# A change to a kernel

A Trainium2 kernel in Tile. Each change is traced through the code before it is run; then its result is given, and at the end why.

## The inputs

From the reference program:

~~~python
kernel_name = 'mk_adaln_ffn_d2_seqx_r4_fc2c5a'
~~~

The reference program's inputs, by name, type and shape:

~~~text
x: float32 [128, 64, 256]
cond_1024: float32 [128, 256]
L0_cond_W: float32 [256, 512]
L0_cond_b: float32 [256]
L0_cond_alpha: float32 [256]
L0_ffn_clip_x: float32 [1]
L0_ffn_clip_down: float32 [1]
L0_ffn_w_gate: float32 [704, 256]
L0_ffn_w_up: float32 [704, 256]
L0_ffn_w_down: float32 [256, 704]
L1_cond_w_q: float32 [256, 256]
L1_cond_b_q: float32 [256]
L1_cond_w_k: float32 [256, 256]
L1_cond_b_k: float32 [256]
L1_cond_w_v: float32 [256, 256]
L1_cond_b_v: float32 [256]
L1_cond_w_o: float32 [256, 256]
L1_cond_b_o: float32 [256]
L1_cond_w_f1: float32 [256, 1024]
L1_cond_b_f1: float32 [1024]
L1_cond_w_f2: float32 [1024, 256]
L1_cond_b_f2: float32 [256]
L1_cond_w_ada: float32 [256, 1536]
L1_cond_b_ada: float32 [1536]
L1_ffn_weight: float32 [256, 256]
L1_ffn_bias: float32 [256]
~~~

## The kernel

This version passes the check below. Parts that the changes do not touch are left out, as marked.

~~~python
import math
from contextlib import ExitStack, nullcontext
import numpy as np
import concourse.bass as bass
import concourse.tile as tile
from concourse import mybir
from concourse.masks import make_identity
from concourse._compat import with_exitstack
F32 = mybir.dt.float32
F32R = mybir.dt.float32r
BF16 = mybir.dt.bfloat16
I8 = mybir.dt.int8
F8 = mybir.dt.float8e4
AF = mybir.ActivationFunctionType
ALU = mybir.AluOpType
AX = mybir.AxisListType
PSUM = bass.MemoryType.PSUM
DRAM = bass.MemoryType.DRAM
P = 128
B, T, D = 128, 64, 256
NT = B * T
NTILE = NT // P
IF = 704
FF = 1024
H, HD = 16, 16
HV = HD + 1
QMAX = 127.0
EPS = 1e-7
EPS2 = EPS * EPS
TINY = 1e-15
ARTANH = (1.0 / 7.0, 1.0 / 5.0, 1.0 / 3.0)
TANH = (-17.0 / 315.0, 2.0 / 15.0, -1.0 / 3.0)
MAX_T = float(np.float32(1.0 - 1e-5))
R = 0.5 * math.log((1.0 + MAX_T) / (1.0 - MAX_T))
MAGIC = 12582912.0
GN = 4 * P
NG = NT // GN
AR = 8
TS = 4
CFG = {'rnd': 'S', 'ef': 8, 'fill': {'x1a': 'V', 'mod0': 'V'}, 'hold': [3, 0], 'mk': 2, 'raw': 1, 'mv': 6, 'xs': 3, 'la': 3, 'sb': 7, 'qks': 'GGGG', 'deq': 'VV', 'first': 1000, 'hb': 2, 'q_h': 'P', 'q_x1': 'P', 'q_xr': 'P', 'q_ot': 'P', 'q_out': 'P', 'q_ada': 'P', 'room': [[0.3, 0.3, 0.55], [0.5, 0.4, 0.2]], 'qv': 64, 'p1': 'GVGVGVGV', 'x1': 3, 'u1': 16, 'u2': 6, 'qkv': 2, 'sq': 1, 'uT1': 2, 'uT2': 2, 'qM': 2, 'kT': 2, 'e': 4, 'oT': 1, 'yT': 1, 'hq': 2, 'hl': 2, 'xr': 1, 'ot': 2, 'ada00': 2, 'ada02': 2, 'ada10': 2, 'ada12': 4, 'dn': 1, 'qk': 2, 'sc': 2, 'ao': 1, 'ml': 1, 'fp': 1, 'mod0': 'GGGV', 'mod1': 'VVVV', 'sqm0': 'SSSS', 'sqm1': 'SSSS', 'su0': 'VVVV', 'su1': 'VGVG', 'q8': 'GGGGGG', 'hqc': 'SSSVVV', 'qm': 'SSSS', 'x1a': 'GV', 'gate0': 'GGGG', 'gate1': 'GGGG', 'yb': 'GG', 'va': 'GGGG', 'sqt': 'SSSS', 'sqg': 'SSSS', 'sqo': 'SSVS', 'f2e': 'SSSS', 'early': 0, 'q8f': 'VVVVVV', 'hqf': 'SSSVVV', 'fl': 1, 'un': 2, 'jsu': 1, 'LA': 5, 'LM': 3, 'tl': 6, 'ord': 1, 'xt': 3, 'q_xt': 'P'}
GT = 4
NGR = NTILE // GT
LA, LM = CFG["LA"], CFG["LM"]
def _beta(a, b):
    return math.exp(math.lgamma(a) + math.lgamma(b) - math.lgamma(a + b))
RATIO = _beta(HD / 2, 0.5) / _beta(D / 2, 0.5)
def bc_in(ap, n):
    return ap.unsqueeze(2).broadcast_to((ap.shape[0], ap.shape[1], n))
def bc_out(ap, n):
    return ap.unsqueeze(1).broadcast_to((ap.shape[0], n, ap.shape[1]))
@with_exitstack
def tile_kernel(ctx, tc, a, out):
    nc = tc.nc
    V, S, G_, PE = nc.vector, nc.scalar, nc.gpsimd, nc.tensor
    dma = nc.sync.dma_start
    x_tok = a["x"].rearrange("b t d -> (b t) d").rearrange("(n p) d -> p n d", p=P)
    out_tok = out.rearrange("b t d -> (b t) d").rearrange("(n p) d -> p n d", p=P)
    const = ctx.enter_context(tc.tile_pool(name="const", bufs=1))
    dram = ctx.enter_context(tc.tile_pool(name="dram", bufs=1, space=DRAM))
    ada_d = dram.tile([B, AR, 6 * D], F32, name="ada_d")
    h_d = dram.tile([NG, 5, P, GN], F32, name="h_d")
    hr_d = dram.tile([NG // 2, P, GN], F32, name="hr_d")
    x1_d = dram.tile([P, NTILE, D], F32, name="x1_d")
    ident = const.tile([P, P], F32, name="ident")
    make_identity(nc, ident)
    def turn(dst, src):
        PE.transpose(dst, src, ident[: src.shape[0], : src.shape[0]])
    ones = const.tile([P, P], F32, name="ones")
    V.memset(ones, 1.0)
    ones3 = const.tile([P, 3, P], BF16, name="ones3")
# ... lines 71 to 73 left out
    mhead = const.tile([P, 4], F32, name="mhead")
    V.tensor_reduce(mhead, ident.rearrange("p (j v d) -> p v j d", v=4, d=HD), AX.XY, ALU.add)
    wt = ctx.enter_context(tc.tile_pool(name="wt", bufs=1))
    wqkv = wt.tile([P, 2, 2, 3 * D], F32R, name="wqkv")
    wm = wt.tile([P, 2, 2, 2 * D], F32R, name="wm")
    wo = wt.tile([P, 2, D], F32, name="wo")
    wfT = wt.tile([P, 2, D], F32, name="wfT")
    wdT = wt.tile([P, 6, D], BF16, name="wdT")
    bo = wt.tile([P, D], F32, name="bo")
    bf2 = wt.tile([P, D], F32, name="bf2")
    bb2 = wt.tile([P, 1], F32, name="bb2")
    rows3 = wt.tile([P, 2 * D], BF16, name="rows3")
    V.memset(rows3, 0.0)
    sdh = wt.tile([P, D], F32, name="sdh")
    cu = wt.tile([P, 1], F32, name="cu")
    ep = ctx.enter_context(tc.tile_pool(name="ep", bufs=1))
    def split(dst, src):
        hi, lo = dst
        S.copy(hi, src)
        G_.tensor_tensor(lo, src, hi.bitcast(F32), ALU.subtract)
    def pmax(pool, ps, dst, src):
        pt = ps.tile([P, 512], F32, name="pt", tag="pt")
        turn(pt[:1, :P], src)
        m = pool.tile([1, 1], F32, name="pmx", tag="pmx", bufs=2)
        V.tensor_reduce(m, pt[:1, :P], AX.X, ALU.max)
        pt = ps.tile([P, 512], F32, name="pt", tag="pt")
        PE.matmul(pt[:, :1], lhsT=ones[:1, :], rhs=m, start=True, stop=True)
        V.tensor_copy(dst, pt[:, :1])
    with ExitStack() as l0:
        fpool = l0.enter_context(tc.tile_pool(name="ffn0", bufs=1, side="right"))
        wgT = fpool.tile([P, 2, IF], BF16, name="wgT")
        wuT = fpool.tile([P, 2, IF], BF16, name="wuT")
        s_g = fpool.tile([P, 6], F32, name="s_g")
        s_u = fpool.tile([P, 6], F32, name="s_u")
        sd_bc = fpool.tile([P, D], F32, name="sd_bc")
        sx = fpool.tile([P, 1], F32, name="sx")
        sig = fpool.tile([P, 2], F32, name="sig")
        sgx = fpool.tile([P, 6], F32, name="sgx")
        sux = fpool.tile([P, 6], F32, name="sux")
        am = fpool.tile([P, 6, NG], F32, name="am")
        am1 = fpool.tile([P, 2], F32, name="am1")
        hs_ = l0.enter_context(ExitStack())
        hpool = hs_.enter_context(tc.tile_pool(name="hs", bufs=1, side="right"))
        with ExitStack() as sc_:
            hsT = hpool.tile([P, 2, T, B], F32, name="hsT")
            hmax = hpool.tile([P, T], F32, name="hmax")
            setup = sc_.enter_context(tc.tile_pool(name="setup", bufs=1))
            wk = sc_.enter_context(tc.tile_pool(name="scan", bufs=3))
            ps_t = sc_.enter_context(tc.tile_pool(name="ps_t", bufs=3, space=PSUM))
            ps_z = sc_.enter_context(tc.tile_pool(name="ps_z", bufs=2, space=PSUM))
            WT = setup.tile([P, 4, D], F32, name="WT")
            dma(out=WT, in_=a["c_WT"].rearrange("(k p) n -> p k n", p=P))
            h0T = setup.tile([P, 2, B], F32, name="h0T")
            dma(out=h0T, in_=a["condT"].rearrange("(c p) b -> p c b", p=P))
            alpha = setup.tile([P, 2], F32, name="alpha")
            dma(out=alpha, in_=a["c_alphaT"])
            leak = setup.tile([P, 2], F32, name="leak")
            V.tensor_scalar(leak, alpha, -1.0, 1.0, ALU.mult, ALU.add)
            xT = a["xT"].rearrange("(c p) t b -> p c (t b)", p=P)
            xts = []
            def load_x(n):
                t = wk.tile([P, 2, TS * B], F32, name="xt", tag="xt", bufs=3)
                dma(out=t, in_=xT[:, :, n * TS * B : (n + 1) * TS * B])
                xts.append(t)
            load_x(0)
            def split3(src, n_, e):
                out = []
                for i in range(3):
                    part = setup.tile([n_, src.shape[1]], BF16, name=f"s3p{i}", tag=f"s3p{n_}{src.shape[1]}{i}")
                    e.tensor_copy(part, src)
                    if i < 2:
                        e.tensor_tensor(src, src, part, ALU.subtract)
                    out.append(part)
                return out
            gate3 = setup.tile([P, D], BF16, name="gate3")
            V.memset(gate3, 0.0)
            ones4 = setup.tile([P, TS * B], BF16, name="ones4")
            V.memset(ones4, 1.0)
            def to_rows3(parts, dst):
                for i, part in enumerate(parts):
                    for n in range(part.shape[0]):
                        r = n // 2 * 32 + i
                        dma(out=dst[r : r + 1, n % 2 * D : (n % 2 + 1) * D], in_=part[n : n + 1, :])
            cb = setup.tile([1, D], F32, name="cb")
            dma(out=cb, in_=a["c_b"].partition_broadcast(1))
            to_rows3(split3(cb, 1, V), gate3)
            load_x(1)
            def mx_scale(sc, rc, src):
                V.tensor_reduce(sc, src.rearrange("p (n k) -> p n k", k=32), AX.X, ALU.max,
                                apply_absolute_value=True)
                V.tensor_scalar(sc, sc, 1.0 / 7.5, 1e-30, ALU.mult, ALU.max)
                V.reciprocal(rc, sc)
            def mx_round(q8, t):
                V.tensor_scalar(q8, t, 2.0 ** -6, 2.0 ** -27, ALU.mult, ALU.subtract, saturate=False)
            def bank():
                return ps_t.tile([P, 512], F32, name="pt", tag="pt")
            def stage(shape, src):
                t = setup.tile(shape, F32, name="st", tag="stage", bufs=3)
                dma(out=t, in_=src)
                return t
            def stage2(shape, src):
                t = setup.tile(shape, F32, name="st2", tag="stage2", bufs=2)
                dma(out=t, in_=src)
                return t
            def quant_rows(w, scale):
                V.tensor_reduce(scale, w, AX.X, ALU.max, apply_absolute_value=True)
                V.tensor_scalar(scale, scale, 1.0 / QMAX, None, ALU.mult)
                inv = setup.tile([P, 1], F32, name="winv", tag="winv", bufs=4)
                V.reciprocal(inv, scale)
                G_.tensor_scalar(w, w, inv, MAGIC, ALU.mult, ALU.add)
                G_.tensor_scalar(w, w, -MAGIC, 1.0, ALU.add, ALU.mult)
            def pieces():
                clips = setup.tile([P, 2], F32, name="clips")
# ... lines 187 to 190 left out
                for w, sc, dst in ((a["w_gate"], s_g, wgT), (a["w_up"], s_u, wuT)):
                    wn = setup.tile([P, 6, D], F32, name="wn", tag="stage", bufs=3)
# ... lines 193 to 206 left out
                sd = setup.tile([P, 2], F32, name="sd")
# ... lines 208 to 223 left out
                for c in range(2):
                    diag = setup.tile([P, P], F32, name="diag", tag="diag", bufs=2)
# ... lines 226 to 232 left out
                r4 = setup.tile([4, D], F32, name="r4")
# ... lines 234 to 243 left out
                wsc = setup.tile([P, 2, 16], F32, name="wsc")
# ... lines 245 to 249 left out
                w8 = setup.tile([P, 2 * D], F8, name="w8")
# ... lines 251 to 261 left out
            def products():
                for w in range(2):
                    st = stage2([P, 2, 3 * D], a["w_ada"].rearrange("(c p) k -> p c k", p=P)[:, :, w * 3 * D : (w + 1) * 3 * D])
                    ba = setup.tile([P, 3 * D], F32, name="ba", tag="ba", bufs=2)
# ... lines 266 to 279 left out
                b1T = setup.tile([P, 8], F32, name="b1T")
# ... lines 281 to 283 left out
                r2 = setup.tile([1, 2 * D], F32, name="r2")
                for w, s_ in ((0, s1), (1, s2)):
# ... lines 286 to 291 left out
                    gst = setup.tile([P, 2, D], F32, name="gst", tag="gst", bufs=2)
# ... lines 293 to 308 left out
                bsq = setup.tile([P, 8], F32, name="bsq")
                bs1 = setup.tile([P, 1], F32, name="bs1")
# ... lines 311 to 316 left out
            for i in range(4):
                va = ep.tile([P, H, 2, HV], F32, name=f"va{i}", tag=f"va{i}", bufs=1)
# ... lines 319 to 324 left out
            def z_first(i):
                st = slice(i * B, (i + 1) * B)
                for c in range(2):
                    for k in range(2):
                        PE.matmul(pgs[0][c][:, st], lhsT=WT[:, 2 + k, c * P : (c + 1) * P], rhs=xts[0][:, k, st],
                                  start=(i == 0 and k == 0), stop=False, skip_group_check=True)
            def z_parts(n):
                pgs[n] = [ps_z.tile([P, TS * B], F32, name=f"pg{c}", tag=f"pg{c}") for c in range(2)]
                for c in range(2):
                    sl = slice(c * P, (c + 1) * P)
                    PE.matmul(pgs[n][c], lhsT=gate3[:, sl], rhs=ones4, start=True, stop=False)
                    for k in range(2):
                        PE.matmul(pgs[n][c], lhsT=WT[:, 2 + k, sl], rhs=xts[n][:, k, :],
                                  start=False, stop=(k == 1))
                        yield
            pgs[0] = [ps_z.tile([P, TS * B], F32, name=f"pg{c}", tag=f"pg{c}") for c in range(2)]
            z_first(0)
            for n in range(T // TS):
# ... lines 343 to 347 left out
                for i in range(TS):
# ... lines 349 to 360 left out
                    for c in range(2):
                        gate = wk.tile([P, B], F32, name="gate", tag=f"gate{c}", bufs=2)
                        S.activation(gate, pg[c][:, st], AF.Sigmoid)
                        with tc.issue_after(lv.ins) if c else nullcontext():
                            V.tensor_tensor(gate, gate, z[:, c, :], ALU.mult)
                        lv = V.scalar_tensor_tensor(gate, hp[:, c, :], leak[:, c : c + 1], gate, ALU.mult, ALU.add)
# ... lines 367 to 369 left out
                    with tc.issue_after(lv.ins), tc.issue_after(ls.ins), tc.issue_after(lp.ins):
# ... lines 371 to 374 left out
                        for q in range(2):
                            if t < CFG["hold"][q]:
                                continue
                            left[q] = [min(l, 0.0) + r for l, r in zip(left[q], CFG["room"][q])]
                            while min(left[q]) > 0:
                                cost = next(todo[q], None)
                                if cost is None:
                                    break
                                left[q] = [l - c for l, c in zip(left[q], cost)]
                for _ in ahead:
                    pass
# ... lines 386 to 388 left out
            hm = setup.tile([P, 2], F32, name="hm")
# ... lines 390 to 392 left out
            isx = hpool.tile([P, 1], F32, name="isx")
            V.reciprocal(isx, sx)
            V.tensor_scalar(sgx, s_g, sx, None, ALU.mult)
            V.tensor_scalar(sux, s_u, sx, None, ALU.mult)
        xpool = l0.enter_context(tc.tile_pool(name="xq", bufs=1))
        xqT = xpool.tile([P, 2, NT], BF16, name="xqT")
        fw = l0.enter_context(tc.tile_pool(name="fw", bufs=3))
        xp = hs_.enter_context(tc.tile_pool(name="xp", bufs=3))
        NBB = 8
        for b0 in range(0, B, NBB):
            for c in range(2):
                q8 = xp.tile([P, NBB, T], I8, name="q8", tag="q8")
                src = hsT[:, c, :, b0 : b0 + NBB].rearrange("p t b -> p b t")
                if b0 < CFG["qv"]:
                    V.tensor_scalar(q8, src, isx, None, ALU.mult)
                else:
                    G_.tensor_scalar(q8, src, isx, 0.0, ALU.mult, ALU.add)
                q8f = q8.rearrange("p b t -> p (b t)")
                dst = xqT[:, c, b0 * T : (b0 + NBB) * T]
                if c == 0:
                    V.tensor_copy(dst, q8f)
                else:
                    S.copy(dst, q8f)
        hs_.close()
        ps_a = l0.enter_context(tc.tile_pool(name="ps_a", bufs=3, space=PSUM))
        ps_t = l0.enter_context(tc.tile_pool(name="ps_t2", bufs=1, space=PSUM))
        cnt, silu = [0], []
        def h_chunk(pg, pu, j, at, dst):
            sil = fw.tile([P, GN], F32, name="sil", tag="sil")
            silu.append(S.activation(sil, pg, AF.Silu, scale=sgx[:, j : j + 1]))
            hv = fw.tile([P, GN], F32, name="hv", tag="hv", bufs=6)
            cnt[0] += 1
            if CFG["p1"][cnt[0] % 8] == "G":
                uv = fw.tile([P, GN], F32, name="uv", tag="uv")
                S.activation(uv, pu, AF.Copy, scale=sux[:, j : j + 1])
                G_.tensor_tensor(hv, uv, sil, ALU.mult)
            else:
                V.scalar_tensor_tensor(hv, pu, sux[:, j : j + 1], sil, ALU.mult, ALU.mult)
            V.tensor_reduce(am[:, j, at : at + 1], hv, AX.X, ALU.max, apply_absolute_value=True)
            dma(out=dst, in_=hv)
        V.memset(am, 0.0)
        for tb in range(NG):
            sl = slice(tb * GN, (tb + 1) * GN)
            for j in range(5):
                pg = ps_a.tile([P, GN], F32, name="pgate", tag="pgate")
                pu = ps_a.tile([P, GN], F32, name="pup", tag="pup")
                for ps, w in ((pg, wgT), (pu, wuT)):
                    for c in range(2):
                        PE.matmul(ps, lhsT=w[:, c, j * P : (j + 1) * P], rhs=xqT[:, c, sl],
                                  start=(c == 0), stop=(c == 1))
                h_chunk(pg, pu, j, tb, h_d[tb, j])
            if tb % 2:
                pg = ps_a.tile([P, GN], F32, name="pgate", tag="pgate")
                pu = ps_a.tile([P, GN], F32, name="pup", tag="pup")
                for ps, w in ((pg, wgT), (pu, wuT)):
                    for c in range(2):
                        for q in range(2):
                            s2 = slice((tb - 1 + q) * GN, (tb + q) * GN)
                            PE.matmul(ps[q * 64 : (q + 1) * 64], lhsT=w[:, c, 640:IF], rhs=xqT[:, c, s2],
                                      start=(c == 0), stop=(c == 1))
                h_chunk(pg, pu, 5, tb, hr_d[tb // 2])
        V.tensor_reduce(am1[:, 0:1], am, AX.XY, ALU.max)
        pmax(fpool, ps_t, am1[:, 1:2], am1[:, 0:1])
        sh = fpool.tile([P, 1], F32, name="sh")
        V.tensor_scalar(sh[:, 0:1], am1[:, 1:2], sig[:, 1:2], 1.0 / QMAX, ALU.mult, ALU.mult)
        V.reciprocal(cu, sh[:, 0:1])
        V.tensor_scalar(sdh, sd_bc, sh[:, 0:1], None, ALU.mult)
    fused(ctx, tc, a, out_tok, x_tok, locals())
def fused(ctx, tc, a, out_tok, x_tok, L):
    nc = tc.nc
    V, S, G_, PE = nc.vector, nc.scalar, nc.gpsimd, nc.tensor
    dma = nc.sync.dma_start
    with tc.issue_after(L["silu"][-1].ins):
        S.preload_act_table_set("natural_log_exp_and_others")
    wqkv, wm, wo, wfT, wdT = (L[k] for k in ("wqkv", "wm", "wo", "wfT", "wdT"))
    bo, bf2, bb2, rows3, sdh, cu = (L[k] for k in ("bo", "bf2", "bb2", "rows3", "sdh", "cu"))
    ones, ones3, mhead, turn = (L[k] for k in ("ones", "ones3", "mhead", "turn"))
    ada_d, h_d, hr_d, x1_d = (L[k] for k in ("ada_d", "h_d", "hr_d", "x1_d"))
    mx_scale, mx_round, ep, vas = (L[k] for k in ("mx_scale", "mx_round", "ep", "vas"))
    pl = ctx.enter_context(tc.tile_pool(name="fp", bufs=2))
    ps = ctx.enter_context(tc.tile_pool(name="fps", bufs=1, space=PSUM))
    one = ones[:, 0:1]
    len_pow = 4 * GT
    nhalf = ep.tile([P, len_pow], F32, name="nhalf", tag="nhalf", bufs=1)
    G_.memset(nhalf, -0.5)
    PASSES = ((0, 0), (1, 0), (0, 1))
    ENG = {"V": V, "G": G_, "S": S}
    Q = {"P": nc.sync, "S": S, "G": G_}
    def move(key, out, in_):
        Q[CFG["q_" + key]].dma_start(out=out, in_=in_)
    at = [0]
    def mk(name, n=2 * GT, bufs=CFG["mk"]):
        return pl.tile([P, n], F32, name=name, tag=name, bufs=bufs)
    class Pairs:
        def __init__(self, tag):
            self.t = [big(tag, [P, 2, D]) for _ in range(GT // 2)]
        def __getitem__(self, g):
            return self.t[g // 2][:, g % 2, :]
    def pick(key, g):
        es = CFG[key]
        if at[0] < CFG["ef"]:
            es = CFG["fill"].get(key, es)
        return es[g % len(es)]
    def bank(tag):
        return ps.tile([P, 512], F32, name=tag, tag=tag, bufs=CFG[tag])
    def big(tag, shape, dt=F32):
        return pl.tile(shape, dt, name=tag, tag=tag, bufs=CFG[tag])
    def square_sum(e, tag, src, acc):
        junk = pl.tile([P, D], BF16, name="junk", tag=f"junk{tag}{e}", bufs=1)
        if e == "S":
            S.activation(junk, src, AF.Square, accum_out=acc)
        else:
            V.scalar_tensor_tensor(junk, src, 1.0, src, ALU.mult, ALU.mult, accum_out=acc)
    def scale(e, dst, src, by):
        if e == "S":
            S.activation(dst, src, AF.Copy, scale=by)
        elif e == "V":
            V.tensor_scalar(dst, src, by, None, ALU.mult)
        else:
            G_.tensor_scalar(dst, src, by, 0.0, ALU.mult, ALU.add)
    def series(p, z, cs):
        V.scalar_tensor_tensor(p, z, cs[1] / cs[0], z, ALU.add, ALU.mult)
        V.scalar_tensor_tensor(p, p, cs[2] / cs[0], z, ALU.add, ALU.mult)
    def first(f):
        def g(*args, **kw):
            if not CFG["first"]:
                return f(*args, **kw)
            with tc.high_priority(offset=CFG["first"]):
                return f(*args, **kw)
        return g
    def rsqrt(dst, src, tag):
        if src.shape[1] <= len_pow:
            G_.tensor_tensor(dst, src, nhalf[:, : src.shape[1]], ALU.pow)
            return
        t = pl.tile(list(src.shape), F32, name="rs", tag=f"rs{tag}", bufs=1)
        S.activation(dst, src, AF.Ln)
        S.activation(dst, dst, AF.Exp, scale=-0.5)
        V.tensor_tensor(t, dst, dst, ALU.mult)
        V.scalar_tensor_tensor(t, t, -0.5, src, ALU.mult, ALU.mult)
        V.scalar_tensor_tensor(dst, t, 1.5, dst, ALU.add, ALU.mult)
    @first
    def radial(src, tag, scale=R, top=1.0, plus=None):
        q, t = mk(f"{tag}q", src.shape[1]), mk(f"{tag}r", src.shape[1])
        G_.tensor_scalar(q, src, 0.0 if plus is None else plus, EPS2, ALU.add, ALU.max)
        rsqrt(t, q, tag)
        G_.tensor_scalar(t, t, scale, top, ALU.mult, ALU.min)
        return t
    @first
    def ln_coeffs(mv, xs=None):
        k = lambda name, bufs=1: mk(f"{name}ln", bufs=bufs)
        m, v = mv[:, :, 0], mv[:, :, 1]
# ... lines 544 to 560 left out
        S.activation(l1, n_, AF.Ln, bias=one, scale=1.0)
        S.activation(l2, n_, AF.Ln, bias=one, scale=-1.0)
# ... lines 563 to 575 left out
    def stats(mv, xs, tag):
        bn = pl.tile([P, 6], F32, name="bn", tag=f"bn{tag}", bufs=2)
        V.bn_stats(bn, xs)
        V.bn_aggr(mv, bn)
    def load_ada(which, kind, n_, i):
        t = big(f"ada{which}{kind}", [P, n_, D])
        o = (3 * which + kind) * D
        rows = ada_d[2 * i : 2 * i + 2, :, o : o + n_ * D].rearrange("s r d -> (s r) d")
        move("ada", out=t, in_=rows.unsqueeze(1).broadcast_to((2 * AR, T // AR, n_ * D)))
        return t
    def modulate(src, nm, aa, which, i0, u, un):
        for g in range(GT):
            ss = load_ada(which, 0, 2, i0 + g)
            ug = u[g]
            if pick(f"mod{which}", g) == "G":
                G_.tensor_scalar(ug, src[g], nm[:, g : g + 1], aa[:, g : g + 1], ALU.add, ALU.mult)
                G_.tensor_tensor(ug, ug, ss[:, 1, :], ALU.mult)
                G_.tensor_tensor(ug, ug, ss[:, 0, :], ALU.add)
            else:
                V.scalar_tensor_tensor(ug, src[g], nm[:, g : g + 1], ss[:, 1, :], ALU.add, ALU.mult)
                V.scalar_tensor_tensor(ug, ug, aa[:, g : g + 1], ss[:, 0, :], ALU.mult, ALU.add)
            square_sum(pick(f"sqm{which}", g), f"u{which}", ug, un[:, g : g + 1])
    def clip_ball(u, su, which):
        for g in range(GT):
            scale(pick(f"su{which}", g), u[g], u[g], su[:, g : g + 1])
    def tail_sums(av, gb, sums, g, which, tag):
        aa2, ga2, _ = sums
        square_sum(pick("sqt", g), f"t{tag}", av, aa2[:, g : g + 1])
        ENG[pick(f"gate{which}", g)].tensor_tensor(av, av, gb, ALU.mult)
        square_sum(pick("sqg", g), f"t{tag}", av, ga2[:, g : g + 1])
    def x_dot(xs, av, sums, g, tag):
        junk = pl.tile([P, D], BF16, name="junk", tag=f"junkx{tag}", bufs=1)
        V.tensor_tensor_reduce(out=junk, in0=xs, in1=av, scale=1.0, scalar=0.0,
                               op0=ALU.mult, op1=ALU.add, accum_out=sums[2][:, g : g + 1])
    @first
    def tail_coeffs(ag2, xg, x2s, xs, own, src, cols):
        k = lambda name: mk(f"{name}tc")
        gt = 2 * GT
# ... lines 614 to 622 left out
        S.activation(e, n_, AF.Exp, scale=-2.0)
# ... lines 624 to 653 left out
        return s_, r
    def combine(dst, w, av, r, g):
        V.scalar_tensor_tensor(dst, av, r[:, g : g + 1], w, ALU.mult, ALU.add)
    def two(p):
        return p.rearrange("p (i d) -> p i d", i=2)
    hls = []
    def load_h(pr):
        if pr >= NTILE // 2:
            return
        hl = ep.tile([P, 6, 2 * P], F32, name="hl", tag="hl", bufs=CFG["hl"])
        r = slice(pr // 2 % 2 * 64, pr // 2 % 2 * 64 + 64)
        ts = slice(pr % 2 * 2 * P, (pr % 2 + 1) * 2 * P)
        move("h", out=hl[:, 0:5, :], in_=h_d[pr // 2, :, :, ts].rearrange("j p t -> p j t"))
        move("h", out=hl[r, 5, :], in_=hr_d[pr // 4, r, ts])
        hls.append(hl)
    def runs(key, half):
        es, j = CFG[key], 0
        while j < 5:
            k = j + 1
            while k < 5 and es[k] == es[j]:
                k += 1
            yield es[j], slice(0, P), slice(j, k)
            j = k
        yield es[5], half, slice(5, 6)
    pairs = range(GT // 2)
    HA, HM = slice(0, GT), slice(GT, 2 * GT)
    mvs, x1s, us, uas, ums, tails = {}, {}, {}, {}, {}, {}
    def get_mv(k):
        if k not in mvs:
            mvs[k] = mk("mv", 4 * GT, CFG["mv"]).rearrange("p (g k) -> p g k", k=2)
            if k < 0 or k + LA >= NGR:
                G_.memset(mvs[k], 1.0)
        return mvs[k]
    def get_tail(k):
        if k not in tails:
            t = tails[k] = mk("ag2", 4 * GT, CFG["tl"]), mk("xg", bufs=CFG["tl"]), mk("x2n", bufs=CFG["tl"])
            if not LM <= k < NGR:
                for v in t:
                    G_.memset(v, 1.0)
        return tails[k]
    def sums(k, h):
        ag2, xg, _ = get_tail(k)
        return ag2[:, h], ag2[:, 2 * GT + h.start : 2 * GT + h.stop], xg[:, h]
    def front(i):
        i0 = at[0] = i * GT
        x1 = x1s[i] = Pairs("x1")
        mv1 = get_mv(i - LA)[:, HA, :]
        for h2 in pairs:
            pr = i0 // 2 + h2
            early = pr < CFG["early"]
            grp = pr // 2
            hs_ = slice((grp % 2) * 64, (grp % 2) * 64 + 64)
            hl = hls.pop(0)
            hq = big("hq", [P, 6, 2 * P], BF16)
            q8 = big("hb", [P, 6, 2 * P], I8)
            for e, r, j in runs("q8f" if early else "q8", hs_):
                scale(e, q8[r, j, :], hl[r, j, :], cu[r])
            for e, r, j in runs("hqf" if early else "hqc", hs_):
                if e == "V":
                    V.tensor_copy(hq[r, j, :], q8[r, j, :])
                else:
                    S.copy(hq[r, j, :], q8[r, j, :])
            load_h(pr + CFG["hl"])
            xr = big("xr", [P, 2, D])
            move("xr", out=xr, in_=x_tok[:, i0 + 2 * h2 : i0 + 2 * h2 + 2, :])
            py = bank("dn")
            for i, j in [(i, j) for i in range(2) for j in range(5)] + [(0, 5), (1, 5)]:
                r = slice(0, P) if j < 5 else hs_
                PE.matmul(py[:, i * D : (i + 1) * D], lhsT=hq[r, j, i * P : (i + 1) * P], rhs=wdT[r, j, :],
                          start=(i == 0 and j == 0), stop=(j == 5), skip_group_check=True)
            V.tensor_tensor(x1.t[h2], two(py), bc_out(sdh, 2), ALU.mult)
            ENG[pick("x1a", h2)].tensor_tensor(x1.t[h2], x1.t[h2], xr, ALU.add)
            for g in (2 * h2, 2 * h2 + 1):
                stats(mv1[:, g, :], x1[g], 1)
            move("x1", out=x1_d[:, i0 + 2 * h2 : i0 + 2 * h2 + 2, :], in_=x1.t[h2])
    def attention(i, u, sums):
        i0 = at[0] = i * GT
        oall = u
        tn = mk("tn", GT)
        for h2 in pairs:
            qkv = big("qkv", [P, 2, 3 * D])
            nh = mk("nh", 102, 2)
            uT = big("uT1", [P, 2, 2, 2 * P], F32R)
            pt = bank("qk")
            for c in range(2):
                po = pt[:, c * 256 : (c + 1) * 256].rearrange("p (s g t) -> p s g t", s=2, g=2)
                for i in range(2):
                    turn(po[:, :, i, :], u[2 * h2 + i][:, c * P : (c + 1) * P])
            ptv = two(pt)
            S.copy(uT[:, 0], ptv)
            V.tensor_tensor(uT[:, 1], ptv, uT[:, 0].bitcast(F32), ALU.subtract)
            for xy in range(2):
                cs = slice(xy * P, (xy + 1) * P)
                for lo, hi in ((0, 512), (512, 768)):
                    pm = bank("qk")
                    n_ = hi - lo
                    PE.matmul(pm[:, :n_], lhsT=ones3[:, lo // 512, :], rhs=rows3[:, :n_], start=True, stop=False)
                    for k in range(2):
                        for q, (w, z) in enumerate(PASSES):
                            PE.matmul(pm[:, :n_], lhsT=uT[:, z, k, cs], rhs=wqkv[:, w, k, lo:hi],
                                      start=False, stop=(k == 1 and q == 2))
                    S.copy(qkv[:, xy, lo:hi], pm[:, :n_])
                sq = big("sq", [P, 3 * D])
                S.activation(sq, qkv[:, xy, :], AF.Square)
# ... lines 758 to 777 left out
                ENG[pick("qks", g)].tensor_tensor(qk, qk, bc_in(comb[:, xy * 48 : xy * 48 + 32], HD), ALU.mult)
# ... lines 779 to 781 left out
                    ENG[pick("va", g)].tensor_tensor(
                        va[r, :, s, 0:HD], qkv[r, xy, 512:768].rearrange("p (h d) -> p h d", d=HD),
                        bc_in(comb[r, xy * 48 + 32 : xy * 48 + 48], HD), ALU.mult)
# ... lines 785 to 794 left out
            E = []
# ... lines 796 to 820 left out
            rden = pl.tile([P, H, 2], F32, name="rden", tag="rden", bufs=2)
# ... lines 822 to 830 left out
        for h2 in pairs:
# ... lines 832 to 851 left out
    def mlp(i, u, x2, sums):
        i0 = at[0] = i * GT
        fn2 = mk("fn2", GT)
        for h2 in pairs:
# ... lines 856 to 863 left out
            for i in range(2):
                g = 2 * h2 + i
                pm = bank("ml")
                PE.matmul(pm, lhsT=ones3[:, 2, :], rhs=rows3, start=True, stop=False)
                for k in range(2):
                    cs = slice(k * P, 2 * D)
                    for q, (w, z) in enumerate(PASSES):
                        PE.matmul(pm[:, cs], lhsT=uT[:, z, k, i * P : (i + 1) * P], rhs=wm[:, w, k, cs],
                                  start=False, stop=(k == 1 and q == 2))
                junk3 = pl.tile([P, D], BF16, name="junk3", tag="junkz", bufs=1)
                V.tensor_tensor_reduce(out=junk3, in0=pm[:, :D], in1=u[g], scale=1.0, scalar=0.0,
                                       op0=ALU.mult, op1=ALU.add, accum_out=fn2[:, g : g + 1])
                if pick("f2e", g) == "S":
                    S.copy(u[g], pm[:, D:])
                else:
                    V.tensor_copy(u[g], pm[:, D:])
        cf = radial(fn2, "cf", plus=bb2)
        av = u
        for g in range(GT):
            V.scalar_tensor_tensor(av[g], u[g], cf[:, g : g + 1], bf2,
                                   ALU.mult, ALU.add)
            gb = load_ada(1, 2, 1, i0 + g)
            tail_sums(av[g], gb[:, 0, :], sums, g, 1, "m")
            x_dot(x2[g], av[g], sums, g, "m")
        return av
    def fp6(i, av, s2):
        i0 = at[0] = i * GT
        sab = mk("sab", GT)
        S.activation(sab, s2, AF.Abs)
        for h2 in pairs:
            y = av.t[h2].rearrange("p g d -> p (g d)")
            yb = y.rearrange("p (n k) -> p n k", k=32)
            msc, mrc = mk("msc", 16), mk("mrc", 16)
            V.tensor_reduce(msc, yb, AX.X, ALU.max, apply_absolute_value=True)
            of = lambda v: v.rearrange("p (i n) -> p i n", i=2)
            hh = slice(2 * h2, 2 * h2 + 2)
            V.scalar_tensor_tensor(of(msc), of(msc), 1.0 / 7.5, bc_in(sab[:, hh], 8), ALU.mult, ALU.mult)
            V.tensor_scalar(msc, msc, 1e-30, None, ALU.max)
            V.reciprocal(mrc, msc)
            V.tensor_tensor(of(mrc), of(mrc), bc_in(s2[:, hh], 8), ALU.mult)
            ENG[pick("yb", h2)].tensor_tensor(yb, yb, bc_in(mrc, 32), ALU.mult)
            y8 = pl.tile([P, 2 * D], F8, name="y8", tag="y8", bufs=2)
            if pick("rnd", h2) == "S":
                S.activation(y8, y, AF.Copy, bias=-(2.0 ** -27), scale=2.0 ** -6, saturate=False)
            else:
                mx_round(y8, y)
            ENG[pick("deq", h2)].tensor_tensor(yb, y8.rearrange("p (n k) -> p n k", k=32), bc_in(msc, 32), ALU.mult)
            pt = bank("fp")
            for i in range(2):
                for c in range(2):
                    o = (2 * i + c) * P
                    turn(pt[:, o : o + P], y[:, o : o + P])
            yT = big("yT", [P, 4, P])
            S.copy(yT.rearrange("p c t -> p (c t)"), pt)
            pm = bank("fp")
            for i in range(2):
                o = pm[:, i * D : (i + 1) * D]
                PE.matmul(o, lhsT=ones3[:, 1, :], rhs=rows3[:, D:], start=True, stop=False)
                for c in range(2):
                    PE.matmul(o, lhsT=yT[:, 2 * i + c, :], rhs=wfT[:, c, :], start=False, stop=(c == 1))
            ot = big("ot", [P, 2, D])
            move("ot", out=ot, in_=x1_d[:, i0 + 2 * h2 : i0 + 2 * h2 + 2, :])
            V.tensor_tensor(ot, two(pm), ot, ALU.add)
            move("out", out=out_tok[:, i0 + 2 * h2 : i0 + 2 * h2 + 2, :], in_=ot)
    def norms(k, xs):
        on_a, on_m = k + LA < NGR, k >= 0
        mv = mvs.pop(k)
        un, nm = mk("un"), mk("nm")
        if not (on_a and on_m):
            G_.memset(un, 1.0)
        x2n, la = ln_coeffs(mv, xs)
        V.tensor_scalar(nm, mv[:, :, 0], -1.0, None, ALU.mult)
        todo = []
        if on_m:
            um = ums[k] = Pairs("u2")
            todo.append((1, k, us[k], um, HM))
        if on_a:
            ua = uas[k + LA] = Pairs("u1")
            todo.append((0, k + LA, x1s[k + LA], ua, HA))
        for which, i, x, u, h in todo:
            at[0] = i * GT
            modulate(x, nm[:, h], la[:, h], which, i * GT, u, un[:, h])
            if not CFG["jsu"]:
                clip_ball(u, radial(un[:, h], f"su{which}"), which)
        if CFG["jsu"]:
            su = radial(un, "su")
            for which, i, x, u, h in todo:
                clip_ball(u, su[:, h], which)
        if on_a:
            G_.tensor_copy(get_tail(k + LA)[2][:, HA], x2n[:, HA])
        if on_m:
            G_.tensor_copy(get_tail(k + LM)[2][:, HM], x2n[:, HM])
    def tail(k):
        on_a, on_m = k < NGR, k >= LM
        own = None
        if on_a:
            own = mk("xss", bufs=CFG["sb"])
            G_.memset(own, 1.0)
            x1 = Pairs("xt")
            for h2 in pairs:
                move("xt", out=x1.t[h2], in_=x1_d[:, GT * k + 2 * h2 : GT * k + 2 * h2 + 2, :])
            for g in range(GT):
                x_dot(x1[g], uas[k][g], sums(k, HA), g, "a")
        ag2, xg, x2n = tails.pop(k)
        s_, r = tail_coeffs(ag2, xg, x2n, xss.pop(k - LM, None), own, HA, HM)
        if on_a:
            u, mv = uas.pop(k), get_mv(k)
            for g in range(GT):
                combine(u[g], x1[g], u[g], r[:, HA], g)
                stats(mv[:, HM, :][:, g, :], u[g], 2)
            us[k] = u
            xss[k] = own
        if on_m:
            u, x2 = ums.pop(k - LM), us.pop(k - LM)
            for g in range(GT):
                combine(u[g], x2[g], u[g], r[:, HM], g)
            return u, s_[:, HM]
    xss = {}
    for pr in range(CFG["hl"]):
        load_h(pr)
    for i in range(CFG["fl"]):
        front(i)
    for k in range(-LA, NGR + LM):
        done = tail(k) if k >= 0 else None
        if done and CFG["ord"] == 0:
            fp6(k - LM, *done)
        if k < NGR:
            norms(k, xss.get(k))
        if done and CFG["ord"] == 1:
            fp6(k - LM, *done)
        if 0 <= k < NGR:
            mlp(k, ums[k], us[k], sums(k + LM, HM))
        if k + LA < NGR:
            attention(k + LA, uas[k + LA], sums(k + LA, HA))
        if done and CFG["ord"] == 2:
            fp6(k - LM, *done)
        if k + LA + CFG["fl"] < NGR:
            front(k + LA + CFG["fl"])
_INS = {
    "c_b": "L0_cond_b",
# ... lines 1004 to 1009 left out
_OUTS = [((B, T, D), "float32")]
def layouts(inputs):
    g = {k: np.ascontiguousarray(inputs[v]) for k, v in _INS.items()}
    tr = lambda v, *axes: np.ascontiguousarray(np.transpose(np.asarray(v), axes))
    g["xT"] = tr(inputs["x"], 2, 1, 0)
    g["condT"] = tr(inputs["cond_1024"], 1, 0)
    g["c_WT"] = tr(inputs["L0_cond_W"], 1, 0)
    g["c_alphaT"] = tr(np.reshape(inputs["L0_cond_alpha"], (2, P)), 1, 0)
    g["w_f1T"] = tr(inputs["L1_cond_w_f1"], 1, 0)
    g["b_f1T"] = tr(np.reshape(inputs["L1_cond_b_f1"], (8, P)), 1, 0)
    return g
def kernel(**inputs):
    import concourse.bacc as _bacc
# ... lines 1023 to 1027 left out
    for name, arr in layouts(inputs).items():
        arrays[f"in_{name}_dram"] = arr
        aps[name] = nc.dram_tensor(
# ... lines 1031 to 1033 left out
    for i, (shape, dtype) in enumerate(_OUTS):
        dt = _mybir.dt.from_np(np.dtype(dtype))
        outs.append(nc.dram_tensor(f"out_{i}_dram", shape, dt, kind="ExternalOutput").ap())
# ... lines 1037 to 1041 left out
~~~

## The check

Each version is built for the chip and then run in the instruction-level simulator with its race detector on. The run must end, and the outputs must be finite and agree with the reference within bounds. A version can fail by a data race, a semaphore race, a deadlock, NaN or inf, wrong values, a read of memory that it has not written, or a refusal by the build. The simulator fills memory that was never written with NaN and refuses most reads of bytes that still belong to an earlier tile. Tile gives a tile its slot at its first write; tiles of one tag take their slots in the order in which the code first writes them, while other ready work may be reordered; a deadlock over slots is found when the kernel is built. The race detector takes semaphore waits and drains, with what follows from them, as order. Queue order serves between TensorE's matmuls and transposes, except in the row-tile case below; on another engine it does not order a compute instruction's write after an earlier compute instruction's read, whatever the distance. It also counts as data races, when nothing orders them, two engines on one PSUM bank and 32-partition quadrant, reads included; two matmuls from different row tiles of one tiling mode into one bank and quadrant; and two Pool instructions in which different Q7 cores both read or both write the same 16 partitions, the cores being counted from each operand's start partition. A wait on an engine's compute instruction covers its earlier compute instructions. Most reads of SBUF or PSUM bytes last written under another tensor's name are refused, padding included.

## Change 1, to the kernel above

~~~diff
--- before.py
+++ after.py
@@ -36,8 +36,9 @@
 GN = 4 * P
 NG = NT // GN
 AR = 8
+NK = 4
 TS = 4
-CFG = {'rnd': 'S', 'ef': 8, 'fill': {'x1a': 'V', 'mod0': 'V'}, 'hold': [3, 0], 'mk': 2, 'raw': 1, 'mv': 6, 'xs': 3, 'la': 3, 'sb': 7, 'qks': 'GGGG', 'deq': 'VV', 'first': 1000, 'hb': 2, 'q_h': 'P', 'q_x1': 'P', 'q_xr': 'P', 'q_ot': 'P', 'q_out': 'P', 'q_ada': 'P', 'room': [[0.3, 0.3, 0.55], [0.5, 0.4, 0.2]], 'qv': 64, 'p1': 'GVGVGVGV', 'x1': 3, 'u1': 16, 'u2': 6, 'qkv': 2, 'sq': 1, 'uT1': 2, 'uT2': 2, 'qM': 2, 'kT': 2, 'e': 4, 'oT': 1, 'yT': 1, 'hq': 2, 'hl': 2, 'xr': 1, 'ot': 2, 'ada00': 2, 'ada02': 2, 'ada10': 2, 'ada12': 4, 'dn': 1, 'qk': 2, 'sc': 2, 'ao': 1, 'ml': 1, 'fp': 1, 'mod0': 'GGGV', 'mod1': 'VVVV', 'sqm0': 'SSSS', 'sqm1': 'SSSS', 'su0': 'VVVV', 'su1': 'VGVG', 'q8': 'GGGGGG', 'hqc': 'SSSVVV', 'qm': 'SSSS', 'x1a': 'GV', 'gate0': 'GGGG', 'gate1': 'GGGG', 'yb': 'GG', 'va': 'GGGG', 'sqt': 'SSSS', 'sqg': 'SSSS', 'sqo': 'SSVS', 'f2e': 'SSSS', 'early': 0, 'q8f': 'VVVVVV', 'hqf': 'SSSVVV', 'fl': 1, 'un': 2, 'jsu': 1, 'LA': 5, 'LM': 3, 'tl': 6, 'ord': 1, 'xt': 3, 'q_xt': 'P'}
+CFG = {'rnd': 'S', 'ef': 8, 'fill': {'x1a': 'V', 'mod0': 'V'}, 'hold': [3, 0], 'mk': 2, 'raw': 1, 'mv': 6, 'xs': 3, 'la': 3, 'sb': 7, 'qks': 'GGGG', 'deq': 'VV', 'first': 1000, 'hb': 2, 'q_h': 'P', 'q_x1': 'P', 'q_xr': 'P', 'q_ot': 'P', 'q_out': 'P', 'q_ada': 'P', 'room': [[0.3, 0.3, 0.55], [0.5, 0.4, 0.2]], 'qv': 64, 'p1': 'GVGVGVGV', 'x1': 3, 'u1': 16, 'u2': 6, 'qkv': 2, 'sq': 1, 'uT1': 2, 'uT2': 2, 'qM': 2, 'kT': 2, 'e': 4, 'oT': 1, 'yT': 1, 'hq': 2, 'hl': 2, 'xr': 1, 'ot': 2, 'ada00': 2, 'ada02': 2, 'ada10': 2, 'ada12': 4, 'dn': 1, 'qk': 2, 'sc': 2, 'ao': 1, 'ml': 1, 'fp': 1, 'mod0': 'GGGV', 'mod1': 'VVVV', 'sqm0': 'SSSS', 'sqm1': 'SSSS', 'su0': 'VVVV', 'su1': 'VGVG', 'q8': 'GGGGGG', 'hqc': 'SSSVVV', 'qm': 'SSSS', 'x1a': 'GV', 'gate0': 'GGGG', 'gate1': 'GGGG', 'yb': 'GG', 'va': 'GGGG', 'sqt': 'SSSS', 'sqg': 'SSSS', 'sqo': 'SSVS', 'f2e': 'SSSS', 'early': 0, 'q8f': 'VVVVVV', 'hqf': 'SSSVVV', 'fl': 1, 'un': 2, 'jsu': 1, 'LA': 5, 'LM': 3, 'tl': 6, 'ord': 1, 'xt': 3, 'y8': 2, 'q_xt': 'P'}
 GT = 4
 NGR = NTILE // GT
 LA, LM = CFG["LA"], CFG["LM"]
@@ -100,7 +101,7 @@
         PE.matmul(pt[:, :1], lhsT=ones[:1, :], rhs=m, start=True, stop=True)
         V.tensor_copy(dst, pt[:, :1])
     with ExitStack() as l0:
-        fpool = l0.enter_context(tc.tile_pool(name="ffn0", bufs=1, side="right"))
+        fpool = l0.enter_context(tc.tile_pool(name="ffn0", bufs=1))
         wgT = fpool.tile([P, 2, IF], BF16, name="wgT")
         wuT = fpool.tile([P, 2, IF], BF16, name="wuT")
         s_g = fpool.tile([P, 6], F32, name="s_g")
@@ -399,11 +400,12 @@
         fw = l0.enter_context(tc.tile_pool(name="fw", bufs=3))
         xp = hs_.enter_context(tc.tile_pool(name="xp", bufs=3))
         NBB = 8
-        for b0 in range(0, B, NBB):
+        order = [*range(NK, NG), *range(NK)]
+        for at, b0 in enumerate(NBB * n for n in order):
             for c in range(2):
                 q8 = xp.tile([P, NBB, T], I8, name="q8", tag="q8")
                 src = hsT[:, c, :, b0 : b0 + NBB].rearrange("p t b -> p b t")
-                if b0 < CFG["qv"]:
+                if at * NBB < CFG["qv"]:
                     V.tensor_scalar(q8, src, isx, None, ALU.mult)
                 else:
                     G_.tensor_scalar(q8, src, isx, 0.0, ALU.mult, ALU.add)
@@ -414,13 +416,20 @@
                 else:
                     S.copy(dst, q8f)
         hs_.close()
+        keep = ctx.enter_context(tc.tile_pool(name="keep", bufs=1, side="right"))
+        stay = keep.tile([P, NK * 11 * GN // 2], F32, name="stay", tag="stay")
+        hk = [stay[:, i * 5 * GN : (i + 1) * 5 * GN].rearrange("p (j t) -> p j t", j=5) for i in range(NK)]
+        hkr = [stay[:, (NK * 5 + i) * GN : (NK * 5 + i + 1) * GN].rearrange("p (j t) -> p j t", j=1)
+               for i in range(NK // 2)]
         ps_a = l0.enter_context(tc.tile_pool(name="ps_a", bufs=3, space=PSUM))
         ps_t = l0.enter_context(tc.tile_pool(name="ps_t2", bufs=1, space=PSUM))
         cnt, silu = [0], []
-        def h_chunk(pg, pu, j, at, dst):
+        def h_chunk(pg, pu, j, at, dst, hv=None):
             sil = fw.tile([P, GN], F32, name="sil", tag="sil")
             silu.append(S.activation(sil, pg, AF.Silu, scale=sgx[:, j : j + 1]))
-            hv = fw.tile([P, GN], F32, name="hv", tag="hv", bufs=6)
+            stays = hv is not None
+            if not stays:
+                hv = fw.tile([P, GN], F32, name="hv", tag="hv", bufs=6)
             cnt[0] += 1
             if CFG["p1"][cnt[0] % 8] == "G":
                 uv = fw.tile([P, GN], F32, name="uv", tag="uv")
@@ -429,9 +438,10 @@
             else:
                 V.scalar_tensor_tensor(hv, pu, sux[:, j : j + 1], sil, ALU.mult, ALU.mult)
             V.tensor_reduce(am[:, j, at : at + 1], hv, AX.X, ALU.max, apply_absolute_value=True)
-            dma(out=dst, in_=hv)
+            if not stays:
+                dma(out=dst, in_=hv)
         V.memset(am, 0.0)
-        for tb in range(NG):
+        for tb in order:
             sl = slice(tb * GN, (tb + 1) * GN)
             for j in range(5):
                 pg = ps_a.tile([P, GN], F32, name="pgate", tag="pgate")
@@ -440,7 +450,7 @@
                     for c in range(2):
                         PE.matmul(ps, lhsT=w[:, c, j * P : (j + 1) * P], rhs=xqT[:, c, sl],
                                   start=(c == 0), stop=(c == 1))
-                h_chunk(pg, pu, j, tb, h_d[tb, j])
+                h_chunk(pg, pu, j, tb, h_d[tb, j], hk[tb][:, j, :] if tb < NK else None)
             if tb % 2:
                 pg = ps_a.tile([P, GN], F32, name="pgate", tag="pgate")
                 pu = ps_a.tile([P, GN], F32, name="pup", tag="pup")
@@ -450,7 +460,7 @@
                             s2 = slice((tb - 1 + q) * GN, (tb + q) * GN)
                             PE.matmul(ps[q * 64 : (q + 1) * 64], lhsT=w[:, c, 640:IF], rhs=xqT[:, c, s2],
                                       start=(c == 0), stop=(c == 1))
-                h_chunk(pg, pu, 5, tb, hr_d[tb // 2])
+                h_chunk(pg, pu, 5, tb, hr_d[tb // 2], hkr[tb // 2][:, 0, :] if tb < NK else None)
         V.tensor_reduce(am1[:, 0:1], am, AX.XY, ALU.max)
         pmax(fpool, ps_t, am1[:, 1:2], am1[:, 0:1])
         sh = fpool.tile([P, 1], F32, name="sh")
@@ -469,7 +479,16 @@
     ones, ones3, mhead, turn = (L[k] for k in ("ones", "ones3", "mhead", "turn"))
     ada_d, h_d, hr_d, x1_d = (L[k] for k in ("ada_d", "h_d", "hr_d", "x1_d"))
     mx_scale, mx_round, ep, vas = (L[k] for k in ("mx_scale", "mx_round", "ep", "vas"))
+    hk, hkr, keep = (L[k] for k in ("hk", "hkr", "keep"))
     pl = ctx.enter_context(tc.tile_pool(name="fp", bufs=2))
+    late = {"u2": 2 * D, "uT2": 8 * P, "yT": 4 * P, "ot": 2 * D, "ada10": 2 * D, "ada12": D, "xt": 2 * D, "y8": D // 2}
+    rooms, used = {}, {}
+    def open_late():
+        room, o = keep.tile([P, NK * 11 * GN // 2], F32, name="room", tag="stay"), 0
+        for tag, n in late.items():
+            rooms[tag] = [room[:, o + i * n : o + (i + 1) * n] for i in range(CFG[tag])]
+            o += CFG[tag] * n
+        assert o <= NK * 11 * GN // 2
     ps = ctx.enter_context(tc.tile_pool(name="fps", bufs=1, space=PSUM))
     one = ones[:, 0:1]
     len_pow = 4 * GT
@@ -496,9 +515,15 @@
     def bank(tag):
         return ps.tile([P, 512], F32, name=tag, tag=tag, bufs=CFG[tag])
     def big(tag, shape, dt=F32):
+        if tag in late:
+            i = used[tag] = used.get(tag, -1) + 1
+            v = rooms[tag][i % CFG[tag]]
+            v = v if dt == F32 else v.bitcast(dt)
+            names = "abcd"[: len(shape) - 1]
+            return v.rearrange(f"p ({' '.join(names)}) -> p {' '.join(names)}", **dict(zip(names, shape[1:])))
         return pl.tile(shape, dt, name=tag, tag=tag, bufs=CFG[tag])
     def square_sum(e, tag, src, acc):
-        junk = pl.tile([P, D], BF16, name="junk", tag=f"junk{tag}{e}", bufs=1)
+        junk = pl.tile([P, D], BF16, name="junk", tag=f"junk{e}", bufs=1)
         if e == "S":
             S.activation(junk, src, AF.Square, accum_out=acc)
         else:
@@ -703,17 +728,21 @@
             early = pr < CFG["early"]
             grp = pr // 2
             hs_ = slice((grp % 2) * 64, (grp % 2) * 64 + 64)
-            hl = hls.pop(0)
+            ts = slice(h2 * 2 * P, (h2 + 1) * 2 * P)
+            hl = hls.pop(0) if i >= NK else None
             hq = big("hq", [P, 6, 2 * P], BF16)
             q8 = big("hb", [P, 6, 2 * P], I8)
             for e, r, j in runs("q8f" if early else "q8", hs_):
-                scale(e, q8[r, j, :], hl[r, j, :], cu[r])
+                src = hl[r, j, :] if i >= NK else (hkr[i // 2] if j.start == 5 else hk[i])[r, :, ts][
+                    :, slice(0, 1) if j.start == 5 else j, :]
+                scale(e, q8[r, j, :], src, cu[r])
             for e, r, j in runs("hqf" if early else "hqc", hs_):
                 if e == "V":
                     V.tensor_copy(hq[r, j, :], q8[r, j, :])
                 else:
                     S.copy(hq[r, j, :], q8[r, j, :])
-            load_h(pr + CFG["hl"])
+            if i >= NK:
+                load_h(pr + CFG["hl"])
             xr = big("xr", [P, 2, D])
             move("xr", out=xr, in_=x_tok[:, i0 + 2 * h2 : i0 + 2 * h2 + 2, :])
             py = bank("dn")
@@ -902,7 +931,7 @@
             V.reciprocal(mrc, msc)
             V.tensor_tensor(of(mrc), of(mrc), bc_in(s2[:, hh], 8), ALU.mult)
             ENG[pick("yb", h2)].tensor_tensor(yb, yb, bc_in(mrc, 32), ALU.mult)
-            y8 = pl.tile([P, 2 * D], F8, name="y8", tag="y8", bufs=2)
+            y8 = big("y8", [P, 2 * D], F8)
             if pick("rnd", h2) == "S":
                 S.activation(y8, y, AF.Copy, bias=-(2.0 ** -27), scale=2.0 ** -6, saturate=False)
             else:
@@ -980,10 +1009,12 @@
             return u, s_[:, HM]
     xss = {}
     for pr in range(CFG["hl"]):
-        load_h(pr)
+        load_h(2 * NK + pr)
     for i in range(CFG["fl"]):
         front(i)
     for k in range(-LA, NGR + LM):
+        if k == 0:
+            open_late()
         done = tail(k) if k >= 0 else None
         if done and CFG["ord"] == 0:
             fp6(k - LM, *done)
~~~

### Trace

1. The hunks, in order.
- `NK = 4`; `'y8': 2` joins CFG.
- `ffn0` moves from the right side of SBUF to the default side.
- The xqT quantisation loop runs in `order` = 4..15, 0..3; `at` replaces b0 in the engine choice.
- New right-side pool `keep`, tile `stay` (tag `stay`, bufs 1), views `hk[0..3]` and `hkr[0..1]`.
- `h_chunk` may write into a given view and then skips its tile and its DMA.
- The tb loop follows `order`; tb < 4 goes to hk/hkr.
- `fused`: `late` tags, `open_late` makes `room` under tag `stay`; `big` returns fixed views for late tags.
- `square_sum` junk tags merge.
- `front`: source is hk/hkr for i < NK, else hl; hl pop and `load_h` become conditional.
- y8 goes through `big`.
- First loads start at pair 8; `open_late()` runs at k == 0.

2. Sizes. `stay` is 4*11*512//2 = 11264 floats, 45056 bytes. hk takes 4*5*512 = 10240, hkr 2*512 = 1024: exact. The late sum is u2 6*512 = 3072, uT2 2*1024 = 2048, yT 512, ot 1024, ada10 1024, ada12 4*256 = 1024, xt 3*512 = 1536, y8 2*128 = 256, in all 10496, so the assert holds. Net growth in `fused` is 768 floats (3072 bytes), less the merged junk tags (512 bytes each). The full SBUF total cannot be formed, because many allocations are in unprinted lines.

3. Pools. `hs_.close()` frees hpool on the right before `keep` opens there. With ffn0 now on the other side, nothing of l0 lies on the right under `keep`, so `keep` can outlive l0. `xp` closes above `fw` as before. This closes.

4. Reordered phase one. Block n writes xqT columns n*8*64 = n*512, the same as tb's `sl`. Both loops follow `order`. The remainder at odd tb reads blocks tb-1 and tb; 4,5 ... 14,15, 0,1, 2,3 all have both written. `am` is indexed by tb, so the maximum is unchanged. For tb = 1, hkr[0] gets all 128 partitions; for tb = 3, hkr[1]. Hv views are SBUF F32, legal for Pool and VectorE. Nothing fails here.

5. Intended reads in `front`. Group i covers tokens i*512 to i*512+511, which is tb = i. For h2 the slice `ts` is 0:256 or 256:512. `[r, :, ts][:, slice(0, 1), :]` has shape [64, 1, 256], equal to q8[r, 5:6, :]. With the right i the mapping is correct.

6. Does i keep its value across both trips of `for h2 in pairs`? The loop body contains `for i, j in [(i, j) for i in range(2) for j in range(5)] + [(0, 5), (1, 5)]:`. The comprehension has its own scope, but the `for` statement binds i of `front` itself. Its last item is (1, 5), so after h2 = 0, i is 1. The old body used only `i0` and `pr` after the loop start, so the rebinding was harmless. The new lines `i >= NK`, `hk[i]`, `hkr[i // 2]` stand inside the h2 loop and read it.

7. Trips by hand. front(0), h2 = 0: i = 0, reads hk[0]: right. h2 = 1: i = 1, reads hk[1][:, :, 256:512], data of group 1: wrong tokens. front(1): right on both trips. front(2) and front(3): second pair from hk[1], wrong. front(4), h2 = 0: i = 4, pops pair 8, loads pair 10. h2 = 1: i = 1, hl is None, src is hk[1] again and no load. The same holds for front(5) to front(15): each second pair reads `stay`. So values are already wrong; whether the run gets that far depends on slots.

8. hl bookkeeping. Pops: 12, one per front(4..15). Initial loads 8 and 9, then 10, 12, ..., 30. The list never empties, so there is no Python error. front(5) pops pair 9 in place of 10, also wrong data.

9. Lifetime of `stay`. `room` has the same tag with bufs 1, so its first write needs the release of `stay`, which depends on every accessor of `stay`. By intention the last is front(3), called at k = -3, before `open_late()` at k = 0. By step 7 the accessors include the second pair of front(6) at k = 0 through front(15) at k = 9.

10. Can those reads run before `room` is first written? The first write of `room` is the xt load in tail(0). Its value feeds `x_dot(x1[g], ...)`, `combine(u[g], x1[g], ...)`, then `stats(mv[:, HM, :]...)`, which norms(0) reads whole through `ln_coeffs(mv, xs)` and `V.tensor_scalar(nm, mv[:, :, 0], ...)`. norms(0) modulates x1s[5] with `nm`. `x1` has 3 buffers, and each `front` takes 2. front(6) writes two x1 tiles while the two of front(5) are live until norms(0): its second needs a fourth slot. Later fronts all wait for norms as well.

11. The reads of `stay` go to q8 (`hb`, 2 buffers), then hq, then matmul into `dn` (1 buffer), then `x1.t[h2]`. With x1 blocked, `dn`, hq and hb back up, and the reads of front(15) cannot be reached. The cycle is: `room` first write waits for the release of `stay`; that waits for front(15) h2 = 1; that waits for x1 slots; those wait for norms(0) and on; norms(0) waits for tail(0), whose xt lies in `room`. Reordering of ready work does not break it. The unprinted part of `ln_coeffs` cannot remove the link, since the printed `nm` line reads both halves of mv.

12. Rotation of `u2` views. norms(3) makes Pairs 3 on views 0 and 1, the views of Pairs 0. With `ord` 1, fp6(0) is called after norms(3) and reads Pairs 0. With separate tiles the write waits for the slot until fp6 is done; with views of one tile, dependencies follow code order, so norms(3) would overwrite the combined result before fp6(0) reads it. This is a second wrong-values fault, reached only if step 11 did not stop the build.

13. Remaining places. y8: 128 floats bitcast to F8 give 512 elements. uT2: 1024 words as [2, 2, 256]. ada10 [2, 256] and ada12 [1, 256] fit. Late tags have no printed use before k = 0. Merged junk tiles are write-only outputs and only add slot waits.

14. Ranking. The slot cycle over tag `stay` is certain on every schedule and is found when the kernel is built, before any value exists. The wrong group data and the u2 overwrite would show only in a run. The forecast is a deadlock, caused by the rebinding of i in `front`.

Verdict before the run: it deadlocks (chance of passing: 2 in 100).

### Result

The version deadlocked.

~~~text
DeadlockException: Deadlock detected!
Tile room_5744 (needed by I-5863, InstDMACopy from kernel.py::501) is waiting for a slot of tag 'stay' of pool 'keep' (bufs=1); all of that tag's slots are held by stay_1808.
Tile xss_11200 (needed by I-11201, InstMemset from kernel.py::990) is waiting for a slot of tag 'xss' (without tag= or offset=, a tile's tag is its name) of pool 'fp' (bufs=7); all of that tag's slots are held by xss_10395, xss_5745, xss_6490, xss_7235, xss_7980, xss_8785, xss_9590.
Tile rrtc_7262 (needed by I-7291, InstTensorScalarPtr from kernel.py::676) is waiting for a slot of tag 'rrtc' (without tag= or offset=, a tile's tag is its name) of pool 'fp' (bufs=2); all of that tag's slots are held by rrtc_5772, rrtc_6517.
Tile ada00_5897 (needed by I-5898, InstDMACopy from kernel.py::501) is waiting for a slot of tag 'ada00' (without tag= or offset=, a tile's tag is its name) of pool 'fp' (bufs=2); all of that tag's slots are held by ada00_5883, ada00_5890.
Tile xr_7180 (needed by I-7181, InstDMACopy from kernel.py::501) is waiting for a slot of tag 'xr' (without tag= or offset=, a tile's tag is its name) of pool 'fp' (bufs=1); all of that tag's slots are held by xr_6466.
Tile x1_6423 (needed by I-6481, InstTensorTensor from kernel.py::753) is waiting for a slot of tag 'x1' (without tag= or offset=, a tile's tag is its name) of pool 'fp' (bufs=3); all of that tag's slots are held by x1_5676, x1_5677, x1_6422.
Tile hq_7915 (needed by I-7920, InstTensorCopy from kernel.py::741) is waiting for a slot of tag 'hq' (without tag= or offset=, a tile's tag is its name) of pool 'fp' (bufs=2); all of that tag's slots are held by hq_7170, hq_7204.
Tile dn_7182 (needed by I-7183, InstMatmult from kernel.py::751) is waiting for a slot of tag 'dn' (without tag= or offset=, a tile's tag is its name) of pool 'fps' (bufs=1); all of that tag's slots are held by dn_6468.
[cut]
~~~

## Trying a fix

Steps 6 and 11 found it: room_5744 waits for stay_1808 because `for i, j in` rebinds `i`; x1_6423 is in their chain. Renaming that index restores the group number. Step 12's u2 overwrite needs mending too: `fp6` must precede `norms`, since two more views overrun the assert.

~~~diff
--- before.py
+++ after.py
@@ -747,8 +747,8 @@
             move("xr", out=xr, in_=x_tok[:, i0 + 2 * h2 : i0 + 2 * h2 + 2, :])
             py = bank("dn")
-            for i, j in [(i, j) for i in range(2) for j in range(5)] + [(0, 5), (1, 5)]:
+            for s, j in [(s, j) for s in range(2) for j in range(5)] + [(0, 5), (1, 5)]:
                 r = slice(0, P) if j < 5 else hs_
-                PE.matmul(py[:, i * D : (i + 1) * D], lhsT=hq[r, j, i * P : (i + 1) * P], rhs=wdT[r, j, :],
-                          start=(i == 0 and j == 0), stop=(j == 5), skip_group_check=True)
+                PE.matmul(py[:, s * D : (s + 1) * D], lhsT=hq[r, j, s * P : (s + 1) * P], rhs=wdT[r, j, :],
+                          start=(s == 0 and j == 0), stop=(j == 5), skip_group_check=True)
             V.tensor_tensor(x1.t[h2], two(py), bc_out(sdh, 2), ALU.mult)
             ENG[pick("x1a", h2)].tensor_tensor(x1.t[h2], x1.t[h2], xr, ALU.add)
@@ -1017,10 +1017,8 @@
             open_late()
         done = tail(k) if k >= 0 else None
-        if done and CFG["ord"] == 0:
+        if done and CFG["ord"] < 2:
             fp6(k - LM, *done)
         if k < NGR:
             norms(k, xss.get(k))
-        if done and CFG["ord"] == 1:
-            fp6(k - LM, *done)
         if 0 <= k < NGR:
             mlp(k, ums[k], us[k], sums(k + LM, HM))
~~~

The last reader of `stay` becomes front(3) at k = -3, before `open_late()`, and pairs 8 to 31 are popped in order. `fp6(k - LM)` now reads its u2 views before `norms(k)` rewrites them. The other late views finish their use before they rotate. No space is added. The earlier call shortens the life of `s_`, so it adds no slot cycle. What remains is a late-tag use in a left-out line and the unseen SBUF total. Chance of passing: 82 in 100.

The patched version was refused by the build.

~~~text
DOES NOT COMPILE: [INTERNAL_ERROR] [NCC_INLA001] Unhandled exception with message: === BIR verification failed ===
Reason: Instruction output is consumed by FP32r matmult I-5944 but is not rounded to FP32r
Instruction: I-5870
Opcode: TensorScalarPtr
Instruction Source: (TensorScalarPtr: I-5870)Source Kernel "kernel:"File "kernel.py",line 620
Output index: 0
Argument AP:
Access Pattern: [[11264,128],[1,256]]
Offset: 0
Memory Location: {room_5750}@SB<0,184288>(128x45056)#Internal DebugInfo: <room_5750||[128, 11264]>
[cut]
~~~

### A second try, on top of the first

The build no longer reports the slot cycle, so the first fault is gone and one that it hid now shows. I-5870 is a VectorE instruction writing 256 F32 elements at offset 0 of room_5750, in the `u2` views. The FP32r matmul I-5944 reads the `uT2` view, likely with `wm`; that view starts 6*512 = 3072 floats later, so the two do not overlap. The verifier likely judges writers by whole memory location, and `big` put the F32R operands of `mlp` into one location with F32 data. The change's entry `"uT2": 8 * P` in `late` set this off. The repair has to give `uT2` its own location. The last group of `stay` has 2560 floats and `uT2` needs 2048, so a second tile and tag there costs no space. The message is cut after its trace begins.

~~~diff
--- before.py
+++ after.py
@@ -418,7 +418,9 @@
         hs_.close()
         keep = ctx.enter_context(tc.tile_pool(name="keep", bufs=1, side="right"))
-        stay = keep.tile([P, NK * 11 * GN // 2], F32, name="stay", tag="stay")
-        hk = [stay[:, i * 5 * GN : (i + 1) * 5 * GN].rearrange("p (j t) -> p j t", j=5) for i in range(NK)]
-        hkr = [stay[:, (NK * 5 + i) * GN : (NK * 5 + i + 1) * GN].rearrange("p (j t) -> p j t", j=1)
+        stay = keep.tile([P, (NK * 11 - 10) * GN // 2], F32, name="stay", tag="stay")
+        stay_t = keep.tile([P, 5 * GN], F32, name="stay_t", tag="stay_t")
+        hk = [stay[:, i * 5 * GN : (i + 1) * 5 * GN].rearrange("p (j t) -> p j t", j=5) for i in range(NK - 1)]
+        hk.append(stay_t[:, 0 : 5 * GN].rearrange("p (j t) -> p j t", j=5))
+        hkr = [stay[:, ((NK - 1) * 5 + i) * GN : ((NK - 1) * 5 + i + 1) * GN].rearrange("p (j t) -> p j t", j=1)
                for i in range(NK // 2)]
         ps_a = l0.enter_context(tc.tile_pool(name="ps_a", bufs=3, space=PSUM))
@@ -485,9 +487,14 @@
     rooms, used = {}, {}
     def open_late():
-        room, o = keep.tile([P, NK * 11 * GN // 2], F32, name="room", tag="stay"), 0
+        room, o = keep.tile([P, (NK * 11 - 10) * GN // 2], F32, name="room", tag="stay"), 0
+        room_t = keep.tile([P, 5 * GN], F32, name="room_t", tag="stay_t")
         for tag, n in late.items():
+            if tag == "uT2":
+                assert CFG[tag] * n <= 5 * GN
+                rooms[tag] = [room_t[:, i * n : (i + 1) * n] for i in range(CFG[tag])]
+                continue
             rooms[tag] = [room[:, o + i * n : o + (i + 1) * n] for i in range(CFG[tag])]
             o += CFG[tag] * n
-        assert o <= NK * 11 * GN // 2
+        assert o <= (NK * 11 - 10) * GN // 2
     ps = ctx.enter_context(tc.tile_pool(name="fps", bufs=1, space=PSUM))
     one = ones[:, 0:1]
~~~

The location `room_t` holds only `uT2`, whose writes go through the same F32R view as before, so no F32 writer shares it. The other late tags need 8448 of 8704 floats, and both tiles together keep 11264. The new tag `stay_t` is released after front(3) and first rewritten in mlp(0), which adds no cycle. Risks are left-out `uT2` writes of another dtype, and values or races that no run has yet reached. Chance of passing: 79 in 100.

The patched version passed the check.

The run confirms that the patched version builds, ends and agrees with the reference; it was not run on a chip. The patch cures the faults and keeps groups 0 to 3 on the core, giving up the single tile. The `fp6` hunk was not tested alone. The hunks of the second try mend no wrong value: by the message the `u2` write covers the first 256 floats of `room`, and the `uT2` views begin at 3072. They only give `uT2` a location that the build accepts. "`fp6` must precede" is too strong: with `y8` outside `room`, two more views make exactly 11264. That `uT2` feeds I-5944 rests on left-out lines.

## Why change 1 failed

A tile takes its slot at its first write, as the check says, and an earlier tile gives its slot up only once all its accessors are done. The first message shows `room_5744` waiting for the slot that `stay_1808` holds. Before the change the body of `front` took the group only from `i0` and `pr` after the rebinding.

The write that the message names, I-5863, lies 20 before ada00_5883, which fits the first ada10 load of norms(0). It is not the xt load of tail(0), but both go into `room`.

The second rule comes from the build's second message: a compute output such as this TensorScalarPtr's, which as the message puts it is consumed by an FP32r matmul, must be rounded to FP32r. The separate tiles of tag `uT2` met it before the change. The passing run bears out the reading by whole location, since only the location of `uT2` was changed, and not the dtype of its view.

On a chip. The build stops while the instructions are being ordered, so no program exists and nothing reaches a chip.

The trace in hindsight. The forecast was right. Steps 6, 9, 10 and 11 decided it, and they hold. Recounted: 16 groups; front(6) at k = 0 to front(15) at k = 9; 4 x1 tiles wanted against 3 slots; late sum 10496 of 11264 floats; 12 pops against 13 loads.

The first message confirms `room` against `stay` and the x1 wait. It names a later write than the xt load of step 10, which is first only in code order; the cycle is the same. The wrong group data of steps 7 and 8 and the u2 overwrite of step 12 were never run. The patched version has neither: the renamed index keeps the group, and `fp6(k - LM)` reads its u2 views before `norms(k)` writes them. Step 11 rested only on the printed `nm` line of norms, not on the left-out part of ln_coeffs.

Step 13 checked that the `uT2` views fit, but not what else is written in their location. The build refused that once the cycle was gone.

To carry over. When a change adds reads of an outer name inside a loop body, check whether an inner `for` rebinds that name before the next trip. When a later tile has to take the slot of an earlier one, list the earlier tile's real last accessor and what that accessor waits for. When tiles become views of one tile, check the dtype rules for all its writers, and the order of reads and rewrites, as well as the sizes.
